# A change to a kernel

A Trainium2 kernel in Tile. Each change is traced through the code before it is run; then its result is given, and at the end why.

## The inputs

From the reference program:

~~~python
kernel_name = 'mk_xattn_ffn_d1_seqx_r2_69ca5d'
~~~

The reference program's inputs, by name, type and shape:

~~~text
x: float32 [1, 4096, 512]
ctx_768: float32 [1, 3202, 384]
mask_BxS_bf1: bool [1, 4096]
mask_BxS2_bf1: bool [1, 3202]
L0_xattn_Wq: float32 [512, 128]
L0_xattn_Wk: float32 [384, 128]
L0_xattn_Wv: float32 [384, 512]
L0_xattn_W_film_in: float32 [512, 1024]
L0_xattn_b_film_in: float32 [1024]
L0_xattn_W_film_out: float32 [512, 1024]
L0_xattn_b_film_out: float32 [1024]
L0_xattn_g_norm_in: float32 [512]
L0_xattn_b_norm_in: float32 [512]
L0_xattn_g_norm_out: float32 [512]
L0_xattn_b_norm_out: float32 [512]
L0_xattn_g_ffn: float32 [512]
L0_xattn_b_ffn: float32 [512]
L0_xattn_W1: float32 [512, 2048]
L0_xattn_b1: float32 [2048]
L0_xattn_W2: float32 [2048, 512]
L0_xattn_b2: float32 [512]
L0_xattn_log_dt: float32 [512]
L0_xattn_A_re: float32 [512, 64]
L0_xattn_A_im: float32 [512, 64]
L0_xattn_C_re: float32 [512, 64]
L0_xattn_C_im: float32 [512, 64]
L0_xattn_D_skip: float32 [512]
L0_xattn_mod_gate: float32 []
L0_ffn_w1: float32 [2048, 512]
L0_ffn_conv_w: float32 [2048, 1, 3]
L0_ffn_conv_b: float32 [2048]
L0_ffn_w2: float32 [512, 2048]
~~~

## The kernel

This version passes the check below. Parts that the changes do not touch are left out, as marked.

~~~python
import math
from contextlib import ExitStack
import numpy as np
import concourse.bass as bass
import concourse.tile as tile
from concourse import mybir
from concourse.masks import make_identity
F32 = mybir.dt.float32
BF16 = mybir.dt.bfloat16
I32 = mybir.dt.int32
U8 = mybir.dt.uint8
AF = mybir.ActivationFunctionType
ALU = mybir.AluOpType
AX = mybir.AxisListType
PSUM = bass.MemoryType.PSUM
DRAM = bass.MemoryType.DRAM
P = 128
T = 4096
NT = T // P
D = 512
ND = D // P
G = 3202
# ... lines 23 to 25 left out
H = 4
# ... lines 27 to 33 left out
MAGIC = 12582912.0
NEG_MASK = -1e30
NEG_TAKEN = -3e38
TWO_PI_A = 6.28125
TWO_PI_B = 0.0019340515136718750
TWO_PI_C = 2.0 * math.pi - TWO_PI_A - TWO_PI_B
LN2_A = 0.693359375
LN2_B = math.log(2.0) - LN2_A
class Env:
    def __init__(self, tc, ctx):
        self.tc = tc
        self.nc = nc = tc.nc
        c = self.c = ctx.enter_context(tc.tile_pool(name="const", bufs=1, reuse_waits="tile"))
        self.ident = c.tile([P, P], F32, name="ident")
# ... lines 48 to 71 left out
def attention_general(env, io, x1r, film_out):
    tc, nc, ident = env.tc, env.nc, env.ident
    with ExitStack() as ctx:
        wp = ctx.enter_context(tc.tile_pool(name="a_const", bufs=1, reuse_waits="tile"))
        kT = wp.tile([P, G], F32, name="kT")
# ... lines 77 to 84 left out
        bias = wp.tile([P, D], F32, name="bias")
        pick = wp.tile([P, 4, P], F32, name="pick")
        csc = wp.tile([P, NT], F32, name="csc")
# ... lines 88 to 93 left out
        with tc.tile_pool(name="a_setup", bufs=1, reuse_waits="tile") as sp, tc.tile_pool(
            name="a_setup_ps", bufs=3, space=PSUM, reuse_waits="tile") as pp:
# ... lines 96 to 100 left out
            vm = sp.tile([P, G], U8, name="vm")
# ... lines 102 to 134 left out
            gate = sp.tile([P, 1], F32, name="gate")
# ... lines 136 to 146 left out
            tm = sp.tile([P, NT], U8, name="tm")
# ... lines 148 to 155 left out
        with (
            tc.tile_pool(name="a_s", bufs=5, reuse_waits="tile") as bp,
            tc.tile_pool(name="a_w", bufs=1, reuse_waits="tile") as bw,
            tc.tile_pool(name="a_at", bufs=1, reuse_waits="tile") as ap_,
            tc.tile_pool(name="a_sm", bufs=2, reuse_waits="tile") as sm,
            tc.tile_pool(name="a_ps_s", bufs=2, space=PSUM, reuse_waits="tile") as ps_s,
            tc.tile_pool(name="a_ps_t", bufs=2, space=PSUM, reuse_waits="tile") as ps_t,
            tc.tile_pool(name="a_ps_o", bufs=2, space=PSUM, reuse_waits="tile") as ps_o,
        ):
# ... lines 165 to 170 left out
                pt = ps_t.tile([P, ND, P], F32, name="pt")
# ... lines 172 to 175 left out
                pq = ps_t.tile([P, ND, P], F32, name="pt")
# ... lines 177 to 195 left out
                    ps = ps_s.tile([P, 1024], F32, name="ps")
# ... lines 197 to 230 left out
            def transpose_heads(i, first, heads):
                if first:
                    aTs[i] = ap_.tile([P, NG, P], F32, name="aT")
                for c0 in range(0, NG, 4):
                    n = min(4, NG - c0)
                    pt = ps_t.tile([P, ND, P], F32, name="pt")
# ... lines 237 to 242 left out
                    to = aTs[i][:, c0 : c0 + n, :]
# ... lines 244 to 247 left out
            def epilogue(i):
# ... lines 249 to 256 left out
                pt = ps_t.tile([P, ND, P], F32, name="pt")
# ... lines 258 to 261 left out
                x1 = ap_.tile([P, D], F32, name="x1")
# ... lines 263 to 289 left out
            for k, (i, h) in enumerate(items):
# ... lines 291 to 295 left out
                heads.append(topk(s))
# ... lines 297 to 299 left out
                if h == H - 1:
                    epilogue(i)
GW = 801
GP4 = 4 * GW
NCH = 36
CHW = GP4 // NCH
# ... lines 306 to 312 stand in the diff
        kT = wp.tile([P, H, GW], F32, name="kT")
        ctxn = wp.tile([P, NG, DV], F32, name="ctxn")
        wvf = wp.tile([P, NDV, 4 * D], F32, name="wvf")
        wq = wp.tile([P, ND, P], F32, name="wq")
        rev = wp.tile([P, P], F32, name="rev")
        ones_bf = wp.tile([3, P], BF16, name="ones_bf")
        bias = wp.tile([3, 4 * D], BF16, name="bias")
        csc = wp.tile([P, NT], F32, name="csc")
# ... lines 321 to 323 left out
        nc.gpsimd.affine_select(
            out=rev, in_=rev, compare_op=ALU.not_equal, fill=1.0, base=-(P - 1),
            pattern=[[1, P]], channel_multiplier=1,
        )
        et = mybir.EngineType
# ... lines 329 to 331 left out
        ps_s = ctx.enter_context(tc.tile_pool(name="f_ps_s", bufs=2, space=PSUM, reuse_waits="tile"))
        ps_t = ctx.enter_context(tc.tile_pool(name="f_ps_t", bufs=2, space=PSUM, reuse_waits="tile"))
        ps_o = ctx.enter_context(tc.tile_pool(name="f_ps_o", bufs=2, space=PSUM, reuse_waits="tile"))
        dram = ctx.enter_context(tc.tile_pool(name="f_dram", bufs=2, space=DRAM))
        sm = ctx.enter_context(tc.tile_pool(name="f_sm", bufs=2, reuse_waits="tile"))
# ... lines 337 to 343 left out
        def keys(sp):
            ctxT = sp.tile([P, NDV, GP4], F32, name="ctxT")
            wk = sp.tile([P, NDV, P], F32, name="wk")
            nc.sync.dma_start(wk, io["Wk"].rearrange("(c p) m -> p c m", p=P))
            nc.gpsimd.memset(ctxT[:, :, G:], 0.0)
            for c in range(NDV):
                nc.sync.dma_start(ctxT[:, c, :G], io["ctxT"][c * P : (c + 1) * P, :])
            def product(h, half):
                c0, n = HALVES[half]
                ps = ps_o.tile([P, D], F32, name="po")
                for c in range(NDV):
                    for j in range(4):
                        nc.tensor.matmul(
                            ps[32 * j : 32 * j + 32, :n], wk[:, c, 32 * h : 32 * h + 32],
                            ctxT[:, c, j * GW + c0 : j * GW + c0 + n],
                            start=(c == 0), stop=(c == NDV - 1),
                        )
# ... lines 361 to 401 stand in the diff
            nc.sync.dma_start(g_in, row_broadcast(io["g_norm_in"], D))
            nc.sync.dma_start(b_in, row_broadcast(io["b_norm_in"], D))
            wvT = sp.tile([P, ND, DV], F32, name="wvT")
            nc.sync.dma_start(wvT, io["WvT"].rearrange("(c p) v -> p c v", p=P))
            wfs = []
            def load(q):
                f, n = divmod(q, 2)
                wf = sp.tile([P, ND, D], F32, name="wf", bufs=2)
                name = ("W_film_in", "W_film_out")[f]
                nc.sync.dma_start(
                    wf, io[name].rearrange("(c p) m -> p c m", p=P)[:, :, n * D : (n + 1) * D]
                )
                wfs.append(wf)
            for q in range(2):
                load(q)
            def part(q, v):
                ps = ps_o.tile([P, D], F32, name="po")
# ... lines 419 to 426 left out
                if q == 1:
                    scale, shift = wvf[:, v, :D], wvf[:, v, D : 2 * D]
# ... lines 429 to 435 left out
        xts, xns, qT, m8s, s_of, nms, lbs, aTs, pts, pas, acTs, x1s, fs = (
            {} for _ in range(13)
        )
        def pt_tile():
            return ps_t.tile([P, ND, P], F32, name="pt")
        def load_x(i, name):
            xt = xts[name, i] = sm.tile([P, D], F32, name=name)
            nc.sync.dma_start(xt, io["x"][i * P : (i + 1) * P, :])
# ... lines 444 to 477 left out
        def half_scores(k, half):
# ... lines 479 to 484 left out
            c0, n = HALVES[half]
            for j0 in (0, 2):
                ps = ps_s.tile([P, 2, 512], F32, name="ps")
# ... lines 488 to 625 left out
            cr = x1s["cr", i] = sm.tile([P, 3], F32, name="cr")
# ... lines 627 to 647 left out
        def slot(i, h):
            k = i * H + h
            j = i - 2 if h < 2 else i - 1
            back = 0 <= j < NT
# ... lines 652 to 712 left out
        with tc.tile_pool(name="f_setup", bufs=1, reuse_waits="tile") as sp:
# ... lines 714 to 719 left out
            small_inputs(sp)
            for h in range(H):
                product(h, 0)
                product(h, 1)
        s_pool = [ctx.enter_context(tc.tile_pool(name="f_s", bufs=6, reuse_waits="tile"))]
        sp2 = setup2.enter_context(tc.tile_pool(name="f_setup2", bufs=1, reuse_waits="tile"))
        part = values(sp2)
        load_context()
        half_scores(0, 0)
        half_scores(0, 1)
        for k in range((NT + 2) * H):
            if k == H:
                setup2.close()
                at_pool.append(
# ... lines 734 to 1000 stand in the diff
    nc.vector.tensor_scalar(mx, mx, 1e-5, None, ALU.max)
    nc.vector.reciprocal(sc, mx)
    nc.vector.tensor_scalar(sc, sc, 127.0, None, ALU.mult)
    nc.vector.tensor_scalar(inv, mx, 1.0 / 127.0, None, ALU.mult)
    return inv, sc
def round_clip(nc, out, x, hi, lo):
    nc.vector.tensor_scalar(x, x, MAGIC + hi, MAGIC + lo, ALU.min, ALU.max)
    nc.vector.tensor_scalar(out, x, -MAGIC, None, ALU.add)
TB = 2
NBLK = NT // TB
W = TB * P
BITS = [(0, P)] + [(P + W * j, W) for j in range(NBLK - 1)] + [(T - P, P)]
ALONE = (NBLK - 1, NBLK)
BIT_SLOT = 12
def feed_forwards(env, io, film_out, yT, x2, xq, dq, undo, out):
    tc, nc, ident = env.tc, env.nc, env.ident
    with ExitStack() as ctx:
        def pool(name, bufs, **kw):
            return ctx.enter_context(tc.tile_pool(name=name, bufs=bufs, reuse_waits="tile", **kw))
        wp = pool("b_w", 1)
        w1 = wp.tile([P, ND, HID], F32, name="w1")
        w2 = wp.tile([P, NH, D], F32, name="w2")
        b1 = wp.tile([P, NH], F32, name="b1")
        b2 = wp.tile([P, D], F32, name="b2")
        gf = wp.tile([P, ND], F32, name="gf")
        bf = wp.tile([P, ND], F32, name="bf")
# ... lines 1027 to 1033 left out
        part = wp.tile([P, 16], F32, name="part")
        one = pool("b_one", 1)
        two = pool("b_two", 2)
# ... lines 1037 to 1040 left out
        ps_h = pool("b_ps_h", 2, space=PSUM)
# ... lines 1042 to 1044 left out
        ps_t = pool("b_ps_t", 1, space=PSUM)
        et = mybir.EngineType
# ... lines 1047 to 1049 left out
        xts, yts, fts, rs, mrs, hTs, pts, gs, pos, xrs, ts, xbs = ({} for _ in range(12))
        bit = {}
        def pt_tile():
            return ps_t.tile([P, ND, P], F32, name="pt")
        def load_front(i):
            rows = slice(i * P, (i + 1) * P)
# ... lines 1056 to 1157 left out
            def load(k):
                f = bit["f", j, k] = cvp.tile([P, 2, W], F32, name="cv")
                k = k % 16
                nc.sync.dma_start(
                    f.rearrange("p k t -> p (k t)"),
                    src[k // m * P : (k // m + 1) * P, k % m * D : (k % m + 1) * D],
                )
# ... lines 1165 to 1238 left out
            th = bit["th", j, p] = two.tile([P, 2, W], F32, name="th")
# ... lines 1240 to 1260 left out
            pt = bit["pt", j] = pt_tile()
# ... lines 1262 to 1282 left out
            pt = bit["pt", j] = pt_tile()
# ... lines 1284 to 1430 left out
        def weights(k):
# ... lines 1432 to 1434 left out
            nc.sync.dma_start(
                w2[:, chunks, :], io["W2"].rearrange("(c p) m -> p c m", p=P)[:, chunks, :]
# ... lines 1437 to 1446 left out
                nc.sync.dma_start(cb, io["conv_b"])
def block_kernel(tc, io, out):
    with ExitStack() as ctx:
        env = Env(tc, ctx)
        env.n_tiles = NT
# ... lines 1452 to 1471 stand in the diff
        with tc.If(n > 0):
            attention_general(env, io, x1r, film_out)
            rest()
def unlike(env, missed, masked, bad):
    tc, nc = env.tc, env.nc
    with tc.tile_pool(name="un", bufs=1, reuse_waits="tile") as sp, tc.tile_pool(
        name="un_ps", bufs=1, space=PSUM, reuse_waits="tile") as pp:
        f = sp.tile([P, NT * H], F32, name="f")
        n = sp.tile([P, 1], F32, name="n")
        nc.vector.tensor_scalar(
            f, missed, float(G - KTOP), None, ALU.not_equal, ALU.add, accum_out=n
        )
# ... lines 1484 to 1490 stand in the diff
    def by_pair(m):
        return m.reshape(NPAIR, 2, NS).transpose(1, 2, 0).reshape(P, NPAIR)
    ctx = i["ctx_768"].reshape(G, DV)
    got = {
        "x": i["x"].reshape(T, D),
        "ctx": ctx,
        "ctxT": ctx.T,
        "tmask": i["mask_BxS_bf1"].view(np.uint8).reshape(NT, P).T,
        "vmask": i["mask_BxS2_bf1"].view(np.uint8).reshape(1, G),
# ... lines 1500 to 1506 stand in the diff
        "w1T": i["L0_ffn_w1"].T,
        "w2T": i["L0_ffn_w2"].T,
# ... lines 1509 to 1514 stand in the diff
              "b_norm_in", "g_norm_out", "b_norm_out", "W1", "W2", "b2"):
        got[k] = a[k]
    return {k: np.ascontiguousarray(v) for k, v in got.items()}
def kernel(**inputs):
    import concourse.bacc as bacc
    from concourse.bass_utils import run_bass_kernel_spmd
    nc = bacc.Bacc("TRN2", target_bir_lowering=False, num_devices=1)
    arrays, io = {}, {}
    for name, a in laid_out(inputs).items():
        arrays[f"in_{name}"] = a
        io[name] = nc.dram_tensor(
            f"in_{name}", a.shape, mybir.dt.from_np(a.dtype), kind="ExternalInput"
        ).ap()
    out = nc.dram_tensor("out_x", (T, D), F32, kind="ExternalOutput").ap()
# ... lines 1529 to 1532 left out
~~~

## The check

Each version is built for the chip and then run in the instruction-level simulator with its race detector on. The run must end, and the outputs must be finite and agree with the reference within bounds. A version can fail by a data race, a semaphore race, a deadlock, NaN or inf, wrong values, a read of memory that it has not written, or a refusal by the build. The simulator fills memory that was never written with NaN and refuses most reads of bytes that still belong to an earlier tile. Tile gives a tile its slot at its first write; tiles of one tag take their slots in the order in which the code first writes them, while other ready work may be reordered; a deadlock over slots is found when the kernel is built.

## Change 1, to the kernel above

~~~diff
--- before.py
+++ after.py
@@ -306,7 +306,8 @@
 CW = 124
 TINY = 2.0**-90
 HALVES = ((0, 401), (401, 400))
-def attention(env, io, x1r, film_out, missed, masked):
+TABLE_SLOTS = [NT * H + k for k in (0, 1, 3, 4)]
+def attention(env, io, x1r, film_out, missed, masked, tabs):
     tc, nc, ident = env.tc, env.nc, env.ident
     with ExitStack() as ctx:
         wp = ctx.enter_context(tc.tile_pool(name="f_const", bufs=1, reuse_waits="tile"))
@@ -361,41 +362,44 @@
                 nc.scalar.copy(kT[:, h, c0 : c0 + n], ps[:, :n])
             return product
         def small_inputs(sp):
-            vm = sp.tile([1, G], U8, name="vm")
-            nc.sync.dma_start(vm, io["vmask"])
-            vf = sp.tile([1, G], BF16, name="vf")
-            nc.vector.tensor_scalar(
-                vf, vm, 1.0, None, ALU.not_equal, ALU.add, accum_out=masked[0:1, :]
-            )
+            n = G // 26
+            vm = sp.tile([P, 26], U8, name="vm")
+            nc.gpsimd.memset(vm, 1)
+            rows = io["vmask"][:, : n * 26].rearrange("o (p k) -> (o p) k", k=26)
+            nc.sync.dma_start(vm[:n, :], rows)
+            nc.sync.dma_start(vm[n : n + 1, : G - n * 26], io["vmask"][:, n * 26 :])
+            nc.vector.tensor_scalar(vm, vm, 1.0, None, ALU.not_equal, ALU.add, accum_out=masked)
             gate = sp.tile([P, 1], F32, name="gate")
             nc.sync.dma_start(gate, row_broadcast(io["mod_gate"], 1))
             tm = sp.tile([P, NT], U8, name="tm")
             nc.sync.dma_start(tm, io["tmask"])
-            gb = sp.tile([1, 2, D], F32, name="gb")
-            nc.sync.dma_start(gb[:, 0, :], io["g_norm_in"].unsqueeze(0))
-            nc.sync.dma_start(gb[:, 1, :], io["b_norm_in"].unsqueeze(0))
-            bf = sp.tile([1, 4, D], F32, name="bf")
+            nc.vector.tensor_scalar(csc, tm, gate, 1.0 / H, ALU.mult, ALU.mult)
+            gb = sp.tile([P, 2, 4], F32, name="gb")
+            for k, name in enumerate(("g_norm_in", "b_norm_in")):
+                nc.sync.dma_start(gb[:, k, :], io[name].rearrange("(p r) -> p r", r=4))
+            bf = sp.tile([P, 4, 4], F32, name="bf")
             for f, name in enumerate(("b_film_in", "b_film_out")):
                 nc.sync.dma_start(
-                    bf[:, 2 * f : 2 * f + 2, :].rearrange("p q d -> p (q d)"), io[name].unsqueeze(0)
-                )
-                for half in range(2):
-                    q = 2 * f + half
-                    nc.vector.tensor_scalar(
-                        bf[:, q, :], bf[:, q, :], gate[0:1, :], 1.0 - half, ALU.mult, ALU.add
-                    )
-            nc.vector.tensor_scalar(csc, tm, gate, 1.0 / H, ALU.mult, ALU.mult)
-            t = sp.tile([1, D], F32, name="t_b")
+                    bf[:, 2 * f : 2 * f + 2, :], io[name].rearrange("(q p r) -> p q r", q=2, r=4)
+                )
+            for q in range(4):
+                nc.vector.tensor_scalar(
+                    bf[:, q, :], bf[:, q, :], gate, 1.0 - q % 2, ALU.mult, ALU.add
+                )
+            t = sp.tile([P, 4], F32, name="t_b")
             nc.vector.tensor_mul(t, bf[:, 0, :], gb[:, 1, :])
             nc.vector.tensor_add(bf[:, 1, :], bf[:, 1, :], t)
             nc.vector.tensor_mul(bf[:, 0, :], bf[:, 0, :], gb[:, 0, :])
-            b3 = sp.tile([1, 4 * D], BF16, name="b3")
-            bff = bf.rearrange("p q d -> p (q d)")
+            b3 = sp.tile([P, 3, 4, 4], BF16, name="b3")
+            bd = dram.tile([3, 4 * D], BF16, name="bd", bufs=1)
             for k in range(3):
-                nc.vector.tensor_copy(b3, bff)
+                nc.vector.tensor_copy(b3[:, k, :, :], bf)
                 if k < 2:
-                    nc.vector.tensor_sub(bff, bff, b3)
-                nc.sync.dma_start(bias[k : k + 1, :], b3)
+                    nc.vector.tensor_sub(bf, bf, b3[:, k, :, :])
+                nc.sync.dma_start(
+                    bd[k].rearrange("(q p r) -> p q r", q=4, r=4), b3[:, k, :, :]
+                )
+            nc.sync.dma_start(bias, bd)
         def values(sp):
             g_in = sp.tile([P, D], F32, name="g_in")
             b_in = sp.tile([P, D], F32, name="b_in")
@@ -734,267 +738,446 @@
                     ctx.enter_context(tc.tile_pool(name="f_at", bufs=1, reuse_waits="tile"))
                 )
             slot(*divmod(k, H))
+            if k == NT * H:
+                flat = [s_pool[0].tile([P, GP4], F32, name="s") for _ in range(2)]
+                flat.append(kT.rearrange("p h g -> p (h g)"))
+                steps = state_space_tables(nc, io, tabs, [
+                    f[:, 3 * k * NPAIR : 3 * (k + 1) * NPAIR].rearrange("p (k q) -> p k q", k=3)
+                    for f in flat for k in range(4)
+                ])
+            if k in TABLE_SLOTS:
+                next(steps, None)
             if k < H:
                 for v in range(NDV):
                     part(k, v)
-def exp_(nc, pool, out, x, shape):
-    k = pool.tile(shape, F32, name="ex_k")
-    nc.vector.tensor_scalar(k, x, 1.0 / math.log(2.0), MAGIC, ALU.mult, ALU.add)
-    nc.vector.tensor_scalar(k, k, -MAGIC, -126.0, ALU.add, ALU.max)
-    nc.vector.tensor_scalar(k, k, 127.0, None, ALU.min)
-    r = pool.tile(shape, F32, name="ex_r")
-    nc.vector.scalar_tensor_tensor(r, k, -LN2_A, x, ALU.mult, ALU.add)
-    nc.vector.scalar_tensor_tensor(r, k, -LN2_B, r, ALU.mult, ALU.add)
-    t = pool.tile(shape, F32, name="ex_t")
-    nc.scalar.activation(t, r, AF.Tanh, scale=0.5)
-    nc.vector.tensor_scalar(r, t, -1.0, 1.0, ALU.mult, ALU.add)
-    nc.vector.reciprocal(r, r)
-    nc.vector.scalar_tensor_tensor(r, t, 1.0, r, ALU.add, ALU.mult)
-    ki = pool.tile(shape, I32, name="ex_ki")
-    nc.vector.tensor_scalar(k, k, 127.0, None, ALU.add)
-    nc.vector.tensor_copy(ki, k)
-    nc.vector.tensor_scalar(ki, ki, 23, None, ALU.logical_shift_left)
-    nc.vector.tensor_mul(out, r, ki.bitcast(F32))
-def half_sin_cos(nc, pool, s, c, theta, m, shape):
-    k = pool.tile(shape, F32, name="sc_k")
-    nc.vector.tensor_scalar(k, theta, m / (2.0 * math.pi), MAGIC, ALU.mult, ALU.add)
-    nc.vector.tensor_scalar(k, k, -MAGIC, None, ALU.add)
-    r = pool.tile(shape, F32, name="sc_r")
-    nc.vector.tensor_scalar(r, theta, float(m), None, ALU.mult)
-    for part in (TWO_PI_A, TWO_PI_B, TWO_PI_C):
-        nc.vector.scalar_tensor_tensor(r, k, -part, r, ALU.mult, ALU.add)
-    nc.scalar.activation(s, r, AF.Sin, scale=0.5)
-    nc.vector.scalar_tensor_tensor(k, r, -1.0, r, ALU.mult, ALU.max)
-    nc.vector.tensor_scalar(k, k, -0.5, math.pi / 2, ALU.mult, ALU.add)
-    nc.scalar.activation(c, k, AF.Sin)
 NPAIR = D // 2
-NSB = 8
+NSB = 16
 NGRP = 8
 GP = NPAIR // NGRP
 GC = 2 * GP
-def state_space(env, io, x1r, yT):
+LEVELS = 7
+BLK = 4
+NBL = NT // BLK
+T_CHUNK = 3 * LEVELS
+T_OUT = T_CHUNK + 3 * BLK
+T_IN = T_OUT + 3
+NTAB = T_IN + 2
+def state_space_tables(nc, io, tabs, planes):
+    mul, add, sub = nc.vector.tensor_mul, nc.vector.tensor_add, nc.vector.tensor_sub
+    ts, stt = nc.vector.tensor_scalar, nc.vector.scalar_tensor_tensor
+    outs = [planes[k] for k in range(6)]
+    singles = [p[:, k, :] for p in planes[6:] for k in range(3)]
+    new = lambda: singles.pop()
+    v = {}
+    for name in ("log_dt", "A_re", "A_im", "C_re", "C_im"):
+        v[name] = new()
+        nc.sync.dma_start(v[name], io[name])
+    def store(k, t):
+        nc.sync.dma_start(tabs[k : k + t.shape[1]].rearrange("k p q -> p k q"), t)
+    def exp_before(x, m=1.0):
+        k, r = new(), new()
+        ts(k, x, m / math.log(2.0), MAGIC, ALU.mult, ALU.add)
+        ts(k, k, -MAGIC, -126.0, ALU.add, ALU.max)
+        ts(k, k, 127.0, None, ALU.min)
+        if m != 1.0:
+            ts(r, x, m, None, ALU.mult)
+            x = r
+        stt(r, k, -LN2_A, x, ALU.mult, ALU.add)
+        stt(r, k, -LN2_B, r, ALU.mult, ALU.add)
+        return k, r
+    def exp_after(out, k, r, t):
+        ts(r, t, -1.0, 1.0, ALU.mult, ALU.add)
+        nc.vector.reciprocal(r, r)
+        stt(r, t, 1.0, r, ALU.add, ALU.mult)
+        ts(k, k, 127.0, None, ALU.add)
+        ki = t.bitcast(I32)
+        nc.vector.tensor_copy(ki, k)
+        ts(ki, ki, 23, None, ALU.logical_shift_left)
+        mul(out, r, ki.bitcast(F32))
+    def angle(theta, m):
+        k, r = new(), new()
+        ts(k, theta, m / (2.0 * math.pi), MAGIC, ALU.mult, ALU.add)
+        ts(k, k, -MAGIC, None, ALU.add)
+        ts(r, theta, float(m), None, ALU.mult)
+        for part in (TWO_PI_A, TWO_PI_B, TWO_PI_C):
+            stt(r, k, -part, r, ALU.mult, ALU.add)
+        stt(k, r, -1.0, r, ALU.mult, ALU.max)
+        ts(k, k, -0.5, math.pi / 2, ALU.mult, ALU.add)
+        return r, k
+    k, r = exp_before(v["log_dt"])
+    t = new()
+    nc.scalar.activation(t, r, AF.Tanh, scale=0.5)
+    yield
+    dt = v["log_dt"]
+    exp_after(dt, k, r, t)
+    singles += [k, r, t]
+    a, b = v["log_dt"], new()
+    mul(b, dt, v["A_im"])
+    mul(a, dt, v["A_re"])
+    rc, kc = angle(b, P)
+    r1, k1 = angle(b, 1)
+    ec, xc = exp_before(a, float(P))
+    e1, x1 = exp_before(a)
+    tc_, t1_, th = new(), new(), new()
+    yield
+    for t, x in ((tc_, xc), (t1_, x1), (th, a)):
+        nc.scalar.activation(t, x, AF.Tanh, scale=0.5)
+    for r, k in ((rc, kc), (r1, k1)):
+        nc.scalar.activation(r, r, AF.Sin, scale=0.5)
+        nc.scalar.activation(k, k, AF.Sin)
+    yield
+    def power(out, s, c, e, x, t):
+        exp_after(e, e, x, t)
+        stt(x, s, 2.0, s, ALU.mult, ALU.mult)
+        stt(c, s, 2.0, c, ALU.mult, ALU.mult)
+        ts(out[:, 0, :], x, -1.0, 1.0, ALU.mult, ALU.add)
+        mul(out[:, 0, :], out[:, 0, :], e)
+        mul(out[:, 1, :], c, e)
+        ts(out[:, 2, :], out[:, 1, :], -1.0, None, ALU.mult)
+    w = outs.pop()
+    power(w, r1, k1, e1, x1, t1_)
+    store(0, w)
+    singles += [r1, k1, e1, t1_]
+    t1, t2 = new(), new()
+    def square(out, x):
+        mul(t1, x[:, 0, :], x[:, 0, :])
+        mul(t2, x[:, 1, :], x[:, 1, :])
+        sub(out[:, 0, :], t1, t2)
+        stt(out[:, 1, :], x[:, 0, :], 2.0, x[:, 1, :], ALU.mult, ALU.mult)
+        stt(out[:, 2, :], x[:, 0, :], -2.0, x[:, 1, :], ALU.mult, ALU.mult)
+    x = w
+    for k in range(1, LEVELS):
+        y = outs[k % 2]
+        square(y, x)
+        store(3 * k, y)
+        x = y
+    wc, w2, w4 = outs[2], outs[3], outs[4]
+    power(wc, rc, kc, ec, xc, tc_)
+    store(T_CHUNK, wc)
+    square(w2, wc)
+    store(T_CHUNK + 3, w2)
+    square(w4, w2)
+    store(T_CHUNK + 9, w4)
+    w3 = outs[0]
+    mul(t1, w2[:, 0, :], wc[:, 0, :])
+    mul(t2, w2[:, 1, :], wc[:, 1, :])
+    sub(w3[:, 0, :], t1, t2)
+    mul(t1, w2[:, 0, :], wc[:, 1, :])
+    mul(t2, w2[:, 1, :], wc[:, 0, :])
+    add(w3[:, 1, :], t1, t2)
+    ts(w3[:, 2, :], w3[:, 1, :], -1.0, None, ALU.mult)
+    store(T_CHUNK + 6, w3)
+    er, den, ei = rc, kc, w[:, 1, :]
+    ts(den, th, -1.0, 1.0, ALU.mult, ALU.add)
+    nc.vector.reciprocal(den, den)
+    stt(den, th, 2.0, den, ALU.mult, ALU.mult)
+    ts(er, x1, -1.0, 1.0, ALU.mult, ALU.add)
+    mul(er, er, den)
+    sub(er, er, x1)
+    mul(t1, v["A_re"], v["A_re"])
+    mul(t2, v["A_im"], v["A_im"])
+    add(t1, t1, t2)
+    nc.vector.reciprocal(t1, t1)
+    ts(t1, t1, 2.0, None, ALU.mult)
+    qr, qi = ec, xc
+    mul(qr, er, v["A_re"])
+    mul(t2, ei, v["A_im"])
+    add(qr, qr, t2)
+    mul(qi, ei, v["A_re"])
+    mul(t2, er, v["A_im"])
+    sub(qi, qi, t2)
+    mul(qr, qr, t1)
+    mul(qi, qi, t1)
+    cin, out = outs[2], outs[3]
+    cr, ci = cin[:, 0, :], tc_
+    mul(cr, qr, v["C_re"])
+    mul(t2, qi, v["C_im"])
+    sub(cr, cr, t2)
+    mul(ci, qr, v["C_im"])
+    mul(t2, qi, v["C_re"])
+    add(ci, ci, t2)
+    ts(cin[:, 1, :], ci, -1.0, None, ALU.mult)
+    store(T_IN, cin[:, :2, :])
+    mul(t1, cr, w[:, 0, :])
+    mul(t2, ci, ei)
+    sub(out[:, 0, :], t1, t2)
+    ts(out[:, 1, :], out[:, 0, :], -1.0, None, ALU.mult)
+    mul(t1, cin[:, 1, :], w[:, 0, :])
+    mul(t2, cr, ei)
+    sub(out[:, 2, :], t1, t2)
+    store(T_OUT, out)
+def state_space(env, io, tabs, x1r, yT):
     tc, nc, ident = env.tc, env.nc, env.ident
     with ExitStack() as ctx:
-        cp = ctx.enter_context(tc.tile_pool(name="s_c", bufs=1, reuse_waits="tile"))
-        sh = [P, NPAIR]
-        w = cp.tile([P, 2, NPAIR], F32, name="w")
-        wc = cp.tile([P, 2, NPAIR], F32, name="wc")
-        wx = cp.tile([P, 2, NPAIR], F32, name="wx")
-        cc = cp.tile([P, 4, NPAIR], F32, name="cc")
-        cz = cp.tile([P, NPAIR, 2, 2], F32, name="cz")
-        dskip = cp.tile([2, NPAIR], F32, name="dskip")
-        sz = cp.tile([P, GP, 2, 2, NT], F32, name="sz")
-        nc.sync.dma_start(dskip, io["D_skip"])
-        nc.gpsimd.memset(sz[:64, :, :, 1, :], 0.0)
-        nc.gpsimd.memset(sz[64:, :, :, 0, :], 0.0)
+        def pool(name, bufs, **kw):
+            return ctx.enter_context(tc.tile_pool(name=name, bufs=bufs, reuse_waits="tile", **kw))
         kd = ctx.enter_context(tc.tile_pool(name="s_kd", bufs=1, space=DRAM)).tile(
             [D, 2 * P], F32, name="kd"
         )
-        with tc.tile_pool(name="s_setup", bufs=1, reuse_waits="tile") as sp:
-            zero = sp.tile([P, D // P, P - 1], F32, name="zero")
-            nc.gpsimd.memset(zero, 0.0)
-            nc.sync.dma_start(kd.rearrange("(c p) l -> p c l", p=P)[:, :, : P - 1], zero)
-            v = {}
-            for name in ("A_re", "A_im", "C_re", "C_im", "log_dt"):
-                v[name] = sp.tile(sh, F32, name=name)
-                nc.sync.dma_start(v[name], io[name])
-            def new(name):
-                return sp.tile(sh, F32, name=name)
-            mul, add, sub = nc.vector.tensor_mul, nc.vector.tensor_add, nc.vector.tensor_sub
-            dt, a, b = new("dt"), new("a"), new("b")
-            exp_(nc, sp, dt, v["log_dt"], sh)
-            mul(a, dt, v["A_re"])
-            mul(b, dt, v["A_im"])
-            mag, s, c, t1, t2 = new("mag"), new("sn"), new("cs"), new("t1"), new("t2")
-            def power(m, re, im):
-                half_sin_cos(nc, sp, s, c, b, m, sh)
-                if m == 1:
-                    exp_(nc, sp, mag, a, sh)
-                else:
-                    am = new("am")
-                    nc.vector.tensor_scalar(am, a, float(m), None, ALU.mult)
-                    exp_(nc, sp, mag, am, sh)
-                nc.vector.scalar_tensor_tensor(t1, s, 2.0, s, ALU.mult, ALU.mult)
-                nc.vector.scalar_tensor_tensor(t2, s, 2.0, c, ALU.mult, ALU.mult)
-                nc.vector.tensor_scalar(re, t1, -1.0, 1.0, ALU.mult, ALU.add)
-                mul(re, re, mag)
-                mul(im, t2, mag)
-            power(P, wc[:, 0, :], wx[:, 1, :])
-            nc.vector.tensor_copy(wc[:, 1, :], wc[:, 0, :])
-            nc.vector.tensor_scalar(wx[:, 0, :], wx[:, 1, :], -1.0, None, ALU.mult)
-            power(1, w[:, 0, :], w[:, 1, :])
-            er, th, den = new("er"), new("th"), new("den")
-            nc.scalar.activation(th, a, AF.Tanh, scale=0.5)
-            nc.vector.tensor_scalar(den, th, -1.0, 1.0, ALU.mult, ALU.add)
-            nc.vector.reciprocal(den, den)
-            nc.vector.scalar_tensor_tensor(den, th, 2.0, den, ALU.mult, ALU.mult)
-            nc.vector.tensor_scalar(er, t1, -1.0, 1.0, ALU.mult, ALU.add)
-            mul(er, er, den)
-            sub(er, er, t1)
-            ei = w[:, 1, :]
-            mul(t1, v["A_re"], v["A_re"])
-            mul(t2, v["A_im"], v["A_im"])
-            add(t1, t1, t2)
-            nc.vector.reciprocal(t1, t1)
-            nc.vector.tensor_scalar(t1, t1, 2.0, None, ALU.mult)
-            qr, qi = new("qr"), new("qi")
-            mul(qr, er, v["A_re"])
-            mul(t2, ei, v["A_im"])
-            add(qr, qr, t2)
-            mul(qi, ei, v["A_re"])
-            mul(t2, er, v["A_im"])
-            sub(qi, qi, t2)
-            mul(qr, qr, t1)
-            mul(qi, qi, t1)
-            mul(cc[:, 0, :], qr, v["C_re"])
-            mul(t2, qi, v["C_im"])
-            sub(cc[:, 0, :], cc[:, 0, :], t2)
-            mul(cc[:, 1, :], qr, v["C_im"])
-            mul(t2, qi, v["C_re"])
-            add(cc[:, 1, :], cc[:, 1, :], t2)
-            nc.vector.tensor_scalar(cc[:, 2:4, :], cc[:, 0:2, :], -1.0, None, ALU.mult)
-            nc.gpsimd.memset(cz, 0.0)
+        pw = pool("s_pw", 5)
+        tabp = pool("s_tab", 3)
+        xgp = pool("s_xg", 3)
+        tmp = pool("s_tmp", 6)
+        two = pool("s_two", 2)
+        ygp = pool("s_yg", 6)
+        one = pool("s_one", 1)
+        ps_t = pool("s_ps_t", 2, space=PSUM)
+        ps_u = pool("s_ps_u", 2, space=PSUM)
+        ps_y = pool("s_ps_y", 2, space=PSUM)
+        ps_h = pool("s_ps_h", 2, space=PSUM)
+        et = mybir.EngineType
+        ctx.enter_context(
+            tc.manual_schedule(engines={et.PE, et.Activation, et.DVE, et.Pool, et.SP})
+        )
+        tab, pts, tops, xg, ht, zs, bts, yg, hk, phs = ({} for _ in range(10))
+        mul, add = nc.vector.tensor_mul, nc.vector.tensor_add
+        def temp(n):
+            t = tmp.tile([P, 1024], F32, name="tmp")
+            return t[:, :n]
+        def load(g):
+            tab[g] = tabp.tile([P, NTAB, GP], F32, name="tab")
+            nc.sync.dma_start(
+                tab[g], tabs.rearrange("k p q -> p k q")[:, :, g * GP : (g + 1) * GP]
+            )
+        def load_x(g):
+            xg[g] = xgp.tile([P, NT, GC], F32, name="xg")
+            nc.sync.dma_start(
+                xg[g], x1r.rearrange("(a p) d -> p a d", p=P)[:, :, g * GC : (g + 1) * GC]
+            )
+        def powers(g, k):
+            q = slice(k * NSB, (k + 1) * NSB)
+            pt = pts[g, k] = pw.tile([P, NSB, 2, P], F32, name="pt")
+            nc.gpsimd.memset(pt[:, :, 0, 0], 1.0)
+            nc.gpsimd.memset(pt[:, :, 1, 0], 0.0)
+            for lv in range(LEVELS - 1):
+                n = 2**lv
+                sh = [P, NSB, 2, n]
+                t1, t2 = (
+                    temp(NSB * 2 * n).rearrange("p (q r n) -> p q r n", q=NSB, r=2)
+                    for _ in range(2)
+                )
+                old = pt[:, :, :, :n]
+                wr = tab[g][:, 3 * lv, q].unsqueeze(2).unsqueeze(3).to_broadcast(sh)
+                wi = tab[g][:, 3 * lv + 1 : 3 * lv + 3, q].rearrange("p s q -> p q s")
+                mul(t1, old, wr)
+                mul(t2, old, wi.unsqueeze(3).to_broadcast(sh))
+                add(pt[:, :, :, n : 2 * n], t1, t2[:, :, ::-1, :])
+        def top(g, k):
+            lv, n, pt = LEVELS - 1, P // 2, pts[g, k]
+            for j in range(NSB):
+                q = k * NSB + j
+                nc.scalar.activation(
+                    pt[:, j, :, n:], pt[:, j, :, :n], AF.Copy, scale=tab[g][:, 3 * lv, q : q + 1]
+                )
+            sh = [P, NSB // 2, 2, n]
+            tops[g, k] = []
             for half in range(2):
-                r = slice(64 * half, 64 * half + 64)
-                nc.gpsimd.tensor_copy(cz[r, :, 0, half], cc[r, 0, :])
-                nc.gpsimd.tensor_copy(cz[r, :, 1, half], cc[r, 3, :])
-        pw = ctx.enter_context(tc.tile_pool(name="s_pw", bufs=8, reuse_waits="tile"))
-        two = ctx.enter_context(tc.tile_pool(name="s_two", bufs=2, reuse_waits="tile"))
-        one = ctx.enter_context(tc.tile_pool(name="s_one", bufs=1, reuse_waits="tile"))
-        ps_t = ctx.enter_context(tc.tile_pool(name="s_ps_t", bufs=2, space=PSUM, reuse_waits="tile"))
-        ps_u = ctx.enter_context(tc.tile_pool(name="s_ps_u", bufs=1, space=PSUM, reuse_waits="tile"))
-        ps_k = ctx.enter_context(tc.tile_pool(name="s_ps_k", bufs=2, space=PSUM, reuse_waits="tile"))
-        ps_y = ctx.enter_context(tc.tile_pool(name="s_ps_y", bufs=2, space=PSUM, reuse_waits="tile"))
-        def powers(sb):
-            eng = nc.vector
-            q = slice(sb * NSB, (sb + 1) * NSB)
-            pt = pw.tile([P, NSB, 2, P + 1], F32, name="pt")
-            eng.memset(pt[:, :, 0, 0], 1.0)
-            eng.memset(pt[:, :, 1, 0], 0.0)
-            eng.tensor_copy(pt[:, :, 0, 1], w[:, 0, q])
-            eng.tensor_copy(pt[:, :, 1, 1], w[:, 1, q])
-            t1 = two.tile([P, NSB, 2, P // 2], F32, name="pw_t1")
-            t2 = two.tile([P, NSB, 2, P // 2], F32, name="pw_t2")
-            n = 1
-            while n < P:
-                re, im = pt[:, :, 0, 1 : 1 + n], pt[:, :, 1, 1 : 1 + n]
-                wr = pt[:, :, 0, n : n + 1].to_broadcast([P, NSB, n])
-                wi = pt[:, :, 1, n : n + 1].to_broadcast([P, NSB, n])
-                eng.tensor_mul(t1[:, :, 0, :n], re, wr)
-                eng.tensor_mul(t2[:, :, 0, :n], im, wi)
-                eng.tensor_mul(t1[:, :, 1, :n], im, wr)
-                eng.tensor_mul(t2[:, :, 1, :n], re, wi)
-                eng.tensor_sub(pt[:, :, 0, 1 + n : 1 + 2 * n], t1[:, :, 0, :n], t2[:, :, 0, :n])
-                eng.tensor_add(pt[:, :, 1, 1 + n : 1 + 2 * n], t1[:, :, 1, :n], t2[:, :, 1, :n])
-                n *= 2
-            return pt
-        def chunk_states(g, k, pt, xg, ht):
-            q0 = g * GP + k * NSB
-            ks = two.tile([2, NSB, P], F32, name="ks")
-            for p0 in range(0, NSB, 4):
-                pk = ps_k.tile([2, 4, P], F32, name="ps_k")
-                for p in range(4):
+                js = slice(half * NSB // 2, (half + 1) * NSB // 2)
+                q = slice(k * NSB + js.start, k * NSB + js.stop)
+                wi = tab[g][:, 3 * lv + 1 : 3 * lv + 3, q].rearrange("p s q -> p q s")
+                t2 = temp(NSB * n).rearrange("p (q r n) -> p q r n", q=NSB // 2, r=2)
+                mul(t2, pt[:, js, :, :n], wi.unsqueeze(3).to_broadcast(sh))
+                tops[g, k].append((js, t2))
+        def top_sum(g, k):
+            for js, t2 in tops.pop((g, k)):
+                hi = pts[g, k][:, js, :, P // 2 :]
+                add(hi, hi, t2[:, :, ::-1, :])
+        def turn(g, u):
+            if u == 0:
+                ht[g] = two.tile([P, NT, 2, GP], F32, name="ht")
+                nc.gpsimd.memset(ht[g][:, 0:2, :, :], 0.0)
+            bt = bts[g, u] = two.tile([P, 4, 2, P], F32, name="bt")
+            for p in range(0, 4, 2):
+                ps = ps_t.tile([P, 2, 2, P], F32, name="ps_t")
+                for i in range(2):
+                    q = 4 * u + p + i
                     for ri in range(2):
-                        nc.tensor.matmul(
-                            pk[:, p, :], cz[:, q0 + p0 + p, ri, :], pt[:, p0 + p, ri, :P],
-                            start=(ri == 0), stop=(ri == 1),
+                        nc.tensor.transpose(
+                            ps[:, i, ri, :], pts[g, q // NSB][:, q % NSB, ri, :], ident
                         )
-                nc.scalar.copy(ks[:, p0 : p0 + 4, :], pk)
-            nc.gpsimd.tensor_add(ks[:, :, 0], ks[:, :, 0], dskip[:, q0 : q0 + NSB])
-            nc.sync.dma_start(
-                kd.rearrange("(q c) l -> c q l", c=2)[:, q0 : q0 + NSB, P - 1 : 2 * P - 1], ks
-            )
-            bt = two.tile([P, NSB, 2, P], F32, name="bt")
-            for p0 in range(0, NSB, 2):
-                ps = ps_t.tile([P, 2, 2, P], F32, name="ps_t")
-                for p in range(2):
-                    for ri in range(2):
-                        nc.tensor.transpose(ps[:, p, ri, :], pt[:, p0 + p, ri, 1:], ident)
-                nc.scalar.copy(bt[:, p0 : p0 + 2, :, :], ps)
-            pu = ps_u.tile([P, NSB, 2, 2, NT], F32, name="ps_u")
-            for p in range(NSB):
-                c0 = 2 * (k * NSB + p)
-                rhs = xg[:, :, c0 : c0 + 2].rearrange("p a c -> p c a")
+                nc.scalar.copy(bt[:, p : p + 2, :, :], ps)
+        def chunk(g, u):
+            bt = bts.pop((g, u))
+            pu = ps_u.tile([P, 4, 2, 2, NT], F32, name="ps_u")
+            for p in range(4):
+                c0 = 2 * (4 * u + p)
+                rhs = xg[g][:, :, c0 : c0 + 2].rearrange("p a c -> p c a")
                 for ri in range(2):
                     nc.tensor.matmul(pu[:, p, ri, :, :], bt[:, p, ri, :], rhs, start=True, stop=True)
-            q = slice(k * NSB, (k + 1) * NSB)
             for half in range(2):
                 r = slice(64 * half, 64 * half + 64)
                 for ri in range(2):
                     nc.scalar.copy(
-                        ht[r, 1:, ri, q].rearrange("p a q -> p q a"), pu[r, :, ri, half, : NT - 1]
+                        ht[g][r, 1:, ri, 4 * u : 4 * u + 4],
+                        pu[r, :, ri, half, : NT - 1].rearrange("p q a -> p a q"),
                     )
-        def load(g):
-            xg = two.tile([P, NT, GC], F32, name="xg")
-            nc.sync.dma_start(
-                xg, x1r.rearrange("(a p) d -> p a d", p=P)[:, :, g * GC : (g + 1) * GC]
-            )
-            ht = two.tile([P, NT, 2, GP], F32, name="ht")
-            nc.gpsimd.memset(ht[:, 0, :, :], 0.0)
-            pts = []
-            for k in range(GP // NSB):
-                pts.append(powers(g * (GP // NSB) + k))
-                chunk_states(g, k, pts[k], xg, ht)
-            return pts, xg, ht
-        def store(g, pts, xg, ht):
-            gq = slice(g * GP, (g + 1) * GP)
-            wcg, wxg = wc[:, :, gq], wx[:, :, gq]
-            for a in range(NT - 1):
-                t1 = two.tile([P, 2, GP], F32, name="sc_t1")
-                t2 = two.tile([P, 2, GP], F32, name="sc_t2")
-                nc.vector.tensor_mul(t1, ht[:, a, :, :], wcg)
-                nc.vector.tensor_mul(t2[:, 0, :], ht[:, a, 1, :], wxg[:, 0, :])
-                nc.vector.tensor_mul(t2[:, 1, :], ht[:, a, 0, :], wxg[:, 1, :])
-                nc.vector.tensor_add(t1, t1, t2)
-                nc.vector.tensor_add(ht[:, a + 1, :, :], ht[:, a + 1, :, :], t1)
-            hr, hi = ht[:, :, 0, :], ht[:, :, 1, :]
-            for ri, (u, cu, x, cx) in enumerate(((hr, 0, hi, 3), (hi, 2, hr, 3))):
-                t1 = one.tile([P, NT, GP], F32, name="fd_t1")
-                t2 = one.tile([P, NT, GP], F32, name="fd_t2")
-                nc.vector.tensor_mul(t1, u, cc[:, cu, gq].unsqueeze(1).to_broadcast([P, NT, GP]))
-                nc.vector.tensor_mul(t2, x, cc[:, cx, gq].unsqueeze(1).to_broadcast([P, NT, GP]))
+        def times(g, h, k):
+            n = h.shape[1]
+            sh = [P, n, 2, GP]
+            t = T_CHUNK + 3 * (k - 1)
+            t1, t2 = (
+                temp(n * 2 * GP).rearrange("p (n r q) -> p n r q", n=n, r=2) for _ in range(2)
+            )
+            wr = tab[g][:, t, :].unsqueeze(1).unsqueeze(1).to_broadcast(sh)
+            mul(t1, h, wr)
+            mul(t2, h, tab[g][:, t + 1 : t + 3, :].unsqueeze(1).to_broadcast(sh))
+            add(t1, t1, t2[:, :, ::-1, :])
+            return t1
+        def by_block(g, i, b0, b1):
+            b0, b1, i = b0 + i // BLK, b1 + i // BLK, i % BLK
+            return ht[g].rearrange("p (b i) r q -> p i b r q", i=BLK)[:, i, b0:b1]
+        def scan_inside(g):
+            for i in range(1, BLK):
+                n = NBL if i + 1 < BLK else NBL - 1
+                to = by_block(g, i + 1, 0, n)
+                add(to, to, times(g, by_block(g, i, 0, n), 1))
+        def scan_over(g):
+            for b in range(1, NBL - 1):
+                to = by_block(g, 0, b + 1, b + 2)
+                add(to, to, times(g, by_block(g, 0, b, b + 1), BLK))
+        def scan_into(g):
+            first = by_block(g, 0, 1, NBL)
+            for i in range(1, BLK):
+                to = by_block(g, i, 1, NBL)
+                add(to, to, times(g, first, i))
+        def outputs(g):
+            for a in range(0, NT, NT // 2):
+                h = ht[g][:, a : a + NT // 2, :, :]
+                sh = [P, NT // 2, 2, GP]
+                z, t = (
+                    temp(NT * GP).rearrange("p (a r q) -> p a r q", r=2, q=GP) for _ in range(2)
+                )
+                mul(z, h, tab[g][:, T_OUT : T_OUT + 2, :].unsqueeze(1).to_broadcast(sh))
+                mul(t, h, tab[g][:, T_OUT + 2, :].unsqueeze(1).unsqueeze(1).to_broadcast(sh))
+                add(z, z, t[:, :, ::-1, :])
+                if a == 0:
+                    nc.gpsimd.tensor_copy(z[:, 0, :, :], tab[g][:, T_IN : T_IN + 2, :])
                 for half in range(2):
                     r = slice(64 * half, 64 * half + 64)
-                    eng = nc.vector
-                    eng.tensor_add(
-                        sz[r, :, ri, half, :].rearrange("p q a -> p a q"), t1[r], t2[r]
+                    nc.scalar.copy(
+                        sz[r, :, half, a : a + NT // 2, :], z[r].rearrange("p a r q -> p r a q")
                     )
-            for k in range(GP // NSB):
-                c0 = g * GC + k * 2 * NSB
-                hk = two.tile([P, 2 * NSB, P], F32, name="hk")
+        def between(g, u):
+            py = ps_y.tile([P, 4, P], F32, name="ps_y")
+            for p in range(8):
+                q = 8 * u + p
+                r0 = 64 * (p % 2)
+                for ri in range(2):
+                    nc.tensor.matmul(
+                        py[r0 : r0 + 64, p // 2, :],
+                        sz[:, ri, :, :, q].rearrange("p h a -> p (h a)"),
+                        pts[g, q // NSB][:, q % NSB, ri, :], start=(ri == 0), stop=(ri == 1),
+                    )
+            y = yg[g, u] = ygp.tile([P, 4, P], F32, name="yg")
+            nc.scalar.copy(y, py)
+            q4 = slice((g * GP + 8 * u) // 2, (g * GP + 8 * u) // 2 + 4)
+            nc.gpsimd.tensor_add(y[:, :, 0], y[:, :, 0], dskip[:, q4])
+            for m in range(4):
                 nc.sync.dma_start(
-                    hk,
+                    kd.rearrange("(q m) l -> m q l", m=4)[m : m + 1, q4, P - 1 : 2 * P - 1],
+                    y[32 * m : 32 * m + 1, :, :],
+                )
+        def load_k(g, u):
+            c0 = g * GC + 16 * u
+            for v in range(2):
+                hk[g, u, v] = two.tile([P, 8, P], F32, name="hk")
+                nc.sync.dma_start(
+                    hk[g, u, v],
                     bass.AP(
-                        kd.tensor, kd.offset + c0 * 2 * P, [[1, P], [2 * P, 2 * NSB], [1, P]]
+                        kd.tensor, kd.offset + (c0 + 8 * v) * 2 * P, [[1, P], [2 * P, 8], [1, P]]
                     ),
                 )
-                py = ps_y.tile([P, NSB // 2, P], F32, name="ps_y")
-                for p in range(NSB):
-                    q = k * NSB + p
-                    r0 = 64 * (p % 2)
-                    for ri in range(2):
-                        nc.tensor.matmul(
-                            py[r0 : r0 + 64, p // 2, :], sz[:, q, ri, :, :], pts[k][:, p, ri, :P],
-                            start=(ri == 0), stop=False,
-                        )
-                    for c in range(2):
-                        r = slice(r0 + 32 * c, r0 + 32 * c + 32)
-                        nc.tensor.matmul(
-                            py[r, p // 2, :], xg[:, :, 2 * q + c], hk[:, 2 * p + c, :],
-                            start=False, stop=True,
-                        )
-                yg = two.tile([P, NSB // 2, P], F32, name="yg")
-                nc.scalar.copy(yg, py)
-                nc.sync.dma_start(
-                    bass.AP(yT.tensor, yT.offset + c0 * T, [[P, P], [4 * T, NSB // 2], [1, P]]), yg
-                )
-        pending = None
-        for g in range(NGRP):
-            got = load(g)
-            if pending:
-                store(g - 1, *pending)
-            pending = got
-        store(NGRP - 1, *pending)
+        def inside(g, u):
+            py = phs[g, u] = ps_h.tile([P, 4, P], F32, name="ps_h")
+            for c in range(16):
+                r = slice(32 * (c % 4), 32 * (c % 4) + 32)
+                nc.tensor.matmul(
+                    py[r, c // 4, :], xg[g][:, :, 16 * u + c], hk[g, u, c // 8][:, c % 8, :],
+                    start=True, stop=True,
+                )
+        def store(g, u):
+            y = yg.pop((g, u))
+            nc.vector.scalar_tensor_tensor(y, y, later, phs.pop((g, u)), ALU.mult, ALU.add)
+            c0 = g * GC + 16 * u
+            nc.sync.dma_start(
+                bass.AP(yT.tensor, yT.offset + c0 * T, [[P, P], [4 * T, 4], [1, P]]), y
+            )
+        later = one.tile([P, 1], F32, name="later")
+        dskip = one.tile([P, NPAIR // 2], F32, name="dskip")
+        sz = one.tile([P, 2, 2, NT, GP], F32, name="sz")
+        load(0)
+        nc.sync.dma_start(dskip, io["D_skip"])
+        nc.gpsimd.memset(later, 1.0)
+        for m in range(4):
+            nc.gpsimd.memset(later[32 * m : 32 * m + 1, :], 0.0)
+        def zeros():
+            nc.gpsimd.memset(sz[:64, :, 1, :, :], 0.0)
+            nc.gpsimd.memset(sz[64:, :, 0, :, :], 0.0)
+            zero = ygp.tile([P, 4, P], F32, name="yg")
+            nc.gpsimd.memset(zero, 0.0)
+            nc.sync.dma_start(
+                kd.rearrange("(c p) l -> p c l", p=P)[:, :, : P - 1], zero[:, :, : P - 1]
+            )
+        def round_(g):
+            n1, n2, back = 0 <= g + 1 < NGRP, g + 2 < NGRP, 0 <= g - 1 < NGRP
+            now = 0 <= g < NGRP
+            if g + 3 < NGRP:
+                load(g + 3)
+            if n2:
+                load_x(g + 2)
+            if now:
+                scan_inside(g)
+            if n1:
+                top_sum(g + 1, 1)
+                turn(g + 1, 0)
+                turn(g + 1, 1)
+                chunk(g + 1, 0)
+                turn(g + 1, 2)
+                chunk(g + 1, 1)
+            if back:
+                inside(g - 1, 0)
+                store(g - 1, 0)
+            if now:
+                scan_over(g)
+            for u in range(1, 4):
+                if n1:
+                    turn(g + 1, u + 2)
+                    chunk(g + 1, u + 1)
+                if back:
+                    load_k(g - 1, u)
+                    inside(g - 1, u)
+                if u == 1 and now:
+                    scan_into(g)
+                if back and u < 3:
+                    store(g - 1, u)
+            if now:
+                outputs(g)
+            if back:
+                store(g - 1, 3)
+            if n1:
+                turn(g + 1, 6)
+                chunk(g + 1, 5)
+                turn(g + 1, 7)
+                chunk(g + 1, 6)
+                chunk(g + 1, 7)
+            if n2:
+                powers(g + 2, 0)
+                top(g + 2, 0)
+            if now:
+                for u in range(4):
+                    between(g, u)
+                load_k(g, 0)
+                for k in range(2):
+                    del pts[g, k]
+            if n2:
+                powers(g + 2, 1)
+                top_sum(g + 2, 0)
+                top(g + 2, 1)
+        load(1)
+        for g in range(-2, NGRP + 1):
+            round_(g)
+            if g == -2:
+                zeros()
 def quant_scales(nc, pool, mx, shape):
     inv = pool.tile(shape, F32, name="q_inv")
     sc = pool.tile(shape, F32, name="q_sc")
@@ -1452,20 +1635,21 @@
         dp = ctx.enter_context(tc.tile_pool(name="scratch", bufs=1, space=DRAM))
         x1r = dp.tile([T, D], F32, name="x1r")
         film_out = dp.tile([T, 2 * D], F32, name="film_out")
+        tabs = dp.tile([NTAB, P, NPAIR], F32, name="tabs")
         yT = dp.tile([D, T], F32, name="yT")
         x2 = dp.tile([T, D], F32, name="x2")
         xq = dp.tile([D, T], BF16, name="xq")
         dq = dp.tile([T], F32, name="dq")
         undo = env.c.tile([P, 2], F32, name="undo")
         def rest():
-            state_space(env, io, x1r, yT)
+            state_space(env, io, tabs, x1r, yT)
             feed_forwards(env, io, film_out, yT, x2, xq, dq, undo, out)
         bad = env.c.tile([P, 1], I32, name="bad")
         with tc.tile_pool(name="flags", bufs=1, reuse_waits="tile") as fp:
             missed = fp.tile([P, NT * H], F32, name="missed")
             masked = fp.tile([P, 1], F32, name="masked")
             env.nc.gpsimd.memset(masked, 0.0)
-            attention(env, io, x1r, film_out, missed, masked)
+            attention(env, io, x1r, film_out, missed, masked, tabs)
             unlike(env, missed, masked, bad)
         rest()
         n = env.nc.values_load(bad[0:1, 0:1], min_val=0, max_val=P * NT * H + G)
@@ -1484,7 +1668,7 @@
         nc.vector.tensor_add(n, n, masked)
         ps = pp.tile([P, 1], F32, name="ps_un")
         nc.tensor.matmul(ps, env.ones, n, start=True, stop=True)
-        nc.vector.tensor_copy(bad, ps)
+        nc.scalar.copy(bad, ps)
 def laid_out(inputs):
     i = {k: np.asarray(v) for k, v in inputs.items()}
     a = {k[len("L0_xattn_") :]: v for k, v in i.items() if k.startswith("L0_xattn_")}
@@ -1500,7 +1684,6 @@
         "WvT": a["Wv"].T,
         "mod_gate": a["mod_gate"].reshape(1),
         "log_dt": by_pair(np.repeat(a["log_dt"][:, None], NS, axis=1)),
-        "D_skip": a["D_skip"].reshape(NPAIR, 2).T,
         "b1": a["b1"].reshape(NH, P).T,
         "g_ffn": a["g_ffn"].reshape(ND, P).T,
         "b_ffn": a["b_ffn"].reshape(ND, P).T,
@@ -1509,6 +1692,8 @@
         "conv_w": i["L0_ffn_conv_w"].reshape(NH, P, 3).transpose(1, 0, 2),
         "conv_b": i["L0_ffn_conv_b"].reshape(NH, P).T,
     }
+    d = got["D_skip"] = np.zeros((P, NPAIR // 2), np.float32)
+    d[::32] = a["D_skip"].reshape(NPAIR // 2, 4).T
     for k in ("A_re", "A_im", "C_re", "C_im"):
         got[k] = by_pair(a[k])
     for k in ("Wq", "Wk", "W_film_in", "W_film_out", "b_film_in", "b_film_out", "g_norm_in",
~~~

### Trace

1. Diff in order.
- `attention` gains `tabs`; `TABLE_SLOTS` is 128, 129, 131, 132.
- `small_inputs`: `vm` becomes [128, 26]; `gb`, `bf`, `t_b`, `b3` spread over 128 partitions; new DRAM tile `bd`, read back into `bias`.
- Loop tail: two "s" tiles plus `kT` become 12 planes for the generator `state_space_tables`.
- `state_space` is rewritten: pools `s_pw` 5, `s_tab` 3, `s_xg` 3, `s_tmp` 6, `s_two` 2, `s_yg` 6, `s_one` 1, four PSUM pools of 2; all five engines under `manual_schedule`; rounds g = -2..8.
- `tabs` is a DRAM tile [38, 128, 256]; `bad` is copied by ScalarE; `D_skip` is laid out on rows 0, 32, 64, 96.

2. `small_inputs`. n = 3202 // 26 = 123, and 123*26 = 3198, so 4 bytes go to row 123. `nc.gpsimd.memset(vm, 1)` fills the rest with the value that counts as unmasked, so all 128 accumulators are defined. `"(q p r) -> p q r", q=2, r=4` gives 2*128*4 = 1024 = 2D. The gate is now per partition for [128, 4] slices. The three bf16 residues go to `bd[k]`, and `nc.sync.dma_start(bias, bd)` reads all three rows, a dependence that Tile tracks through the tile `bd`.

3. Are the planes free? Planes 0-3 lie in the first "s" tile, 4-7 in the second, 8-11 in `kT`; 3*4*256 = 3072 columns fit in 3204. `singles.pop()` starts at `kT`, whose twelve rows cover the first trip (5 inputs, k, r, t). The second "s" tile is first written at slot 129, by `exp_before(a)`; the other at 132. The two scores tiles that would have come next are never made after head 127, so these take their place among the six slots. No slot trouble shows in the printed lines.

4. Table values. Power 0 goes to rows 0-2, squares to 3k up to 18, and `T_CHUNK` = 21 holds wc, w2, w3, w4 at 21, 24, 27, 30. `T_OUT` = 33, `T_IN` = 36, `NTAB` = 38. `x1` is left as 2s² by `power`, which is what `er` needs. `out` is (Re cw, -Re cw, -Im cw). In `outputs`, z0 + t1 = Re(cwh) and z1 + t0 = -Im(cwh): right for matmuls against (re, im) of w^l. Row a = 0 is replaced by (cr, -ci), giving the kernel itself, and `later` masks that row out afterwards. The values agree.

5. The scan. `scan_inside` handles H[4b+1..4b+4]; `by_block(g, 4, 0, 7)` is index 0 of blocks 1..7. `scan_over` runs b = 1..6 with w4, up to H[28]; `scan_into` adds wc^i H[4b]. This equals the old 31-step recurrence.

6. PSUM. Each of `ps_t`, `ps_u`, `ps_y`, `ps_h` is 512 fp32 wide, one bank; four tags of two make 8 banks. In `between`, `start=(ri == 0)` is followed directly by its ri = 1 partner, so a later clear in the bank hits only finished groups, the case the Trainium skill's PSUM page allows.

7. SBUF bytes per partition: `pt` 5*16384 = 81920; `tab` 3*4864 = 14592; `xg` 3*8192 = 24576; `tmp` 6*4096 = 24576; `ht`, `bt`, `hk` 2*16384 = 32768; `yg` 6*2048 = 12288; `sz`, `dskip`, `later` about 16928. The sum is 207648. The Trainium skill's SBUF page gives about 208 KiB usable, leaving about 5,200 for the constants; the printed ones (`ident` 512, `undo`, `bad`) fit, but others are left out. No refusal follows.

8. `pt` slots. Round g holds pts[g] and pts[g+1], four tiles; `powers(g + 2, 0)` takes the fifth; `powers(g + 2, 1)` comes after `between(g, u)`, the last reader of pts[g]. Five suffice. `bt`: `turn 2` follows `chunk 0`, two live. `hk`: each pair is consumed by `inside` before the next `load_k`. `yg`: four live at most.

9. `xg` slots, by hand, with `bufs` 3. Round -2 loads xg[0], round -1 xg[1], round 0 xg[2]. Round 1 opens with `load_x(g + 2)` = xg[3]. Which of the three is free? xg[0] is still read in round 1 by `inside(0, u)` for u = 0..3; xg[1] is read in round 2; xg[2] is read by `chunk(2, u)` in this same round. None is, so xg[3] waits for `inside(0, 3)`.

10. Can `inside(0, 3)` come first? It needs `hk[0, 3, v]`, written by `load_k(g - 1, u)` through `nc.sync.dma_start`. So do `inside(0, 1)` and `inside(0, 2)`. Only `load_k(0, 0)` was issued earlier, at the end of round 0. In round 1 the SP instructions are `load(4)`, `load_x(3)`, `store(0, 0)`, `load_k(0, 1)`, and so on. The pool list is `engines={et.PE, et.Activation, et.DVE, et.Pool, et.SP}`, so SP keeps code order. The Trainium skill's DMA page states that any semaphore wait of a DMA happens on the issuing sequencer before dispatch. Hence `load_k(0, 1)` stands behind `load_x(3)`, which waits for a matmul that waits for `load_k(0, 1)` and its successors: a cycle.

11. `tab` slots, same question. The bare `load(1)` and round -2's `load(g + 3)` both load group 1; the first copy has no reader and is freed after its write. Round 0: `load(3)` finds groups 0, 1, 2 live and waits for `outputs(0)`, which needs nothing later on SP, as `back` is false; it clears. Round 1: `load(4)` finds 1, 2, 3 live and waits for `outputs(1)`. On DVE, `store(0, 1)` stands before `outputs(1)` and reads `phs` of `inside(0, 1)`, hence `hk` from `load_k(0, 1)`, behind `load(4)` on SP. This is a second cycle, and `load(4)` is the earlier of the two in SP order.

12. Remaining places, briefly. `kd` zeros are written by `zeros()` after round -2, before `load_k(0, 0)`. `dskip` rows match `y[32 * m]`. `nc.scalar.copy(bad, ps)` is a legal ScalarE PSUM read with an SBUF destination.

13. Weighing. The arithmetic closes. Steps 10 and 11 show two slot cycles in round 1, the first holding whenever SP keeps its written order, the second when SP and DVE both do, as the manual schedule says. Such a cycle over slots is found while the kernel is built, before any value is computed. The remaining doubt is whether `manual_schedule` lets SP pass a blocked load. The forecast is a deadlock, first met at `load(4)`.

Verdict before the run: it deadlocks (chance of passing: 17 in 100).

### Result

The version deadlocked.

~~~text
DeadlockException: Deadlock detected!
Tile tab_17145 (needed by I-17146, InstDMACopy from kernel.py::939) is waiting for a slot of tag 'tab' (without tag= or offset=, a tile's tag is its name) of pool 's_tab' (bufs=3); all of that tag's slots are held by tab_16193, tab_16310, tab_16634.
If the tiles on a line above must be live at the same time, raise bufs= for their tag or give some of them another tag.
  line 1714, in kernel: with tile.TileContext(nc) as tc:
~~~

## Trying a fix

Step 11 found this fault: `tab_17145` is round 1's `load(4)`, and the three holders in `s_tab` (bufs=3) are groups 1, 2 and 3. Step 10's `xg` cycle stands behind it. Both loads must follow the readers that free their slots.

~~~diff
--- before.py
+++ after.py
@@ -1122,8 +1122,4 @@
             n1, n2, back = 0 <= g + 1 < NGRP, g + 2 < NGRP, 0 <= g - 1 < NGRP
             now = 0 <= g < NGRP
-            if g + 3 < NGRP:
-                load(g + 3)
-            if n2:
-                load_x(g + 2)
             if now:
                 scan_inside(g)
@@ -1153,4 +1149,8 @@
             if now:
                 outputs(g)
+            if g + 3 < NGRP:
+                load(g + 3)
+            if n2:
+                load_x(g + 2)
             if back:
                 store(g - 1, 3)
~~~

After `outputs(g)` and `inside(g - 1, 3)` one slot of each tag is free, and everything these need on SP precedes the loads. First uses still follow: `powers(g + 3, 0)` and `chunk(g + 2, 0)` come in round g + 1. Three buffers suffice, so the space total is unchanged. The duplicate `load(1)` has no reader and releases its slot. The remaining risk is a race or wrong value that the deadlock hid; a pass is likely. Chance of passing: 83 in 100.

The patched version passed the check.

The pass confirms that the build now orders the instructions and that the simulator's checks hold; the patched version was not run on a chip. The patch cures the fault. The try's sentence that both loads must follow the readers that free their slots is too strict: in round 0, `load(3)` stands before `outputs(0)` and clears, as step 11 says. A load need only follow, on SP, the transfers that those readers need. The patch gives up issuing both loads at the top of a round, ahead of `scan_inside(g)` and the first three stores. By the code, behind `store(g - 1, 3)` would be another place; it was not tried. Neither load's move was tested alone, so the `xg` cycle rests on the code.

## Why change 1 failed

The rule, from the code and the message: on a queue that keeps code order, a load that waits for a slot must not stand before a transfer that the slot's release needs. Before the change nothing in the printed `state_space` put SP under `manual_schedule`, so other ready work could be reordered round a waiting load.

On a chip. The build stops while the instructions are being ordered, so no program exists and nothing reaches a chip.

The trace in hindsight. Step 11 decided it, and it rightly placed its cycle before that of step 10. The result settles the doubt of step 13 for this build: SP does not pass a blocked load.

The second fault, `load_x(3)` waiting for `inside(0, 3)`, was not run by itself; the patched version lacks it, because `load_x(g + 2)` there follows `load_k(g - 1, 3)` and `inside(g - 1, 3)`. The bare `load(1)` stayed in and did no harm to the check.

Step 7 left the unseen constants open and step 3 leaned on left-out lines for the scores slots; the patched version, with the same pools, settles both as far as build and simulator go.

To carry over. Where a queue keeps code order, count the live tiles of the tag at each load on it that takes a slot. If the load must wait, follow the release of the slot being waited for, through each engine's written order, to see whether it needs a transfer queued behind the load.
